# A change to a kernel

A Trainium2 kernel in raw Bass. Each change is traced through the code before it is run; then its result is given, and at the end why.

## The inputs

From the reference program:

~~~python
kernel_name = 'mk_seq_preln_d1_jaxref_r4_b83001'
_drawn_inputs = setup_inputs
def setup_inputs(seed: int=0):
    np.random.seed(seed)
    _w = jnp.asarray
    def _L0_attn_setup():
        import math
        import jax, jax.numpy as jnp
        import numpy as np
        B, T, D = (2, 512, 512)
        NH, NKV = (32, 8)
        HD = D // NH
        key = jax.random.key(seed)
        kx, kq, kk, kv, ko = jax.random.split(key, 5)
        s = 1.0 / math.sqrt(D)
        return {'x': jax.random.normal(kx, (B, T, D), dtype=jnp.float32), 'wq': jax.random.normal(kq, (D, NH * HD), dtype=jnp.float32) * s, 'wk': jax.random.normal(kk, (D, NKV * HD), dtype=jnp.float32) * s, 'wv': jax.random.normal(kv, (D, NKV * HD), dtype=jnp.float32) * s, 'wo': jax.random.normal(ko, (NH * HD, D), dtype=jnp.float32) * s}
    _L0_attn_in = _L0_attn_setup()
    def _L0_ffn_setup():
        import jax, jax.numpy as jnp
        import numpy as np
        B, T, D = (2, 256, 512)
        E, F, K = (64, 128, 4)
        S, HS = (2, 128 * 4)
        key = jax.random.key(seed)
        ks = jax.random.split(key, 9)
        s = 0.02
        f32 = jnp.float32
        return {'x': jax.random.normal(ks[0], (B, T, D), f32), 'router_w': jax.random.normal(ks[1], (D, E), f32) * s, 'router_bias': jnp.zeros((E,), f32), 'wg': jax.random.normal(ks[2], (E, D, F), f32) * s, 'wu': jax.random.normal(ks[3], (E, D, F), f32) * s, 'wd': jax.random.normal(ks[4], (E, F, D), f32) * s, 'swg': jax.random.normal(ks[5], (S, D, HS), f32) * s, 'swu': jax.random.normal(ks[6], (S, D, HS), f32) * s, 'swd': jax.random.normal(ks[7], (S, HS, D), f32) * s}
    _L0_ffn_in = _L0_ffn_setup()
    _d = {'L0_attn_x': _L0_attn_in['x'], 'L0_attn_wq': _L0_attn_in['wq'], 'L0_attn_wk': _L0_attn_in['wk'], 'L0_attn_wv': _L0_attn_in['wv'], 'L0_attn_wo': _L0_attn_in['wo'], 'L0_ffn_router_w': _L0_ffn_in['router_w'], 'L0_ffn_router_bias': _L0_ffn_in['router_bias'], 'L0_ffn_wg': _L0_ffn_in['wg'], 'L0_ffn_wu': _L0_ffn_in['wu'], 'L0_ffn_wd': _L0_ffn_in['wd'], 'L0_ffn_swg': _L0_ffn_in['swg'], 'L0_ffn_swu': _L0_ffn_in['swu'], 'L0_ffn_swd': _L0_ffn_in['swd']}
    _x0 = _d['L0_attn_x']
    _d['L0_attn_x'] = jax.random.normal(jax.random.fold_in(jax.random.key(seed), 1), (2, 1024, 512), dtype=_x0.dtype)
    del _x0
    return _d
def setup_inputs(seed=0):
    import zlib
    import numpy as np
    out = dict(_drawn_inputs(seed))
    spreads = {'L0_ffn_router_bias': (0.0, 0.8)}
    factors = {'L0_ffn_router_w': 4.74, 'L0_ffn_wg': 4.656, 'L0_ffn_wu': 4.544, 'L0_ffn_wd': 4.568}
    for name, (base, spread) in spreads.items():
        noise = np.random.default_rng([zlib.crc32(name.encode()), seed]).standard_normal(out[name].shape)
        drawn = base * np.exp(spread * noise) if base else spread * noise
        out[name] = jnp.asarray(drawn.astype(out[name].dtype))
    for name, factor in factors.items():
        out[name] = (out[name] * factor).astype(out[name].dtype)
    return out
~~~

## The kernel

This version passes the check below. Parts that the changes do not touch are left out, as marked.

~~~python
import concourse.bass as bass
from concourse import mybir
from contextlib import ExitStack
FP32 = mybir.dt.float32
BF16 = mybir.dt.bfloat16
F16 = mybir.dt.float16
U32 = mybir.dt.uint32
ACT = mybir.ActivationFunctionType
ALU = mybir.AluOpType
AXX = mybir.AxisListType.X
P = 128
BATCH, SEQ, D = 2, 1024, 512
NTOK = BATCH * SEQ
NT = NTOK // P
C = D // P
HEADS, KVH, HD = 32, 8, 16
REP = HEADS // KVH
QT = SEQ // P
BANK = 512
E, F, TOPK = 64, 128, 4
HID = 1024
HC = HID // P
SUB = P // 2
LANES = 8
LANE_TILES = -(-((TOPK * NTOK - E) // SUB + E) // LANES)
SLOTS = LANES * LANE_TILES * SUB
JP = LANES // 2
PAIRS = JP * LANE_TILES
EARLY = 2
TABLE_AT = 4 * EARLY - 3
RANKS_AT = 5
STARTS_AT = 6
YK = 3
EPS = 1e-5
NEG = -1e30
X_SCALE, W_SCALE = 16.0, 64.0
Q_PART = [0, 0, 1, 1, 0, 2]
K_PART = [0, 1, 0, 1, 2, 0]
STACK = len(Q_PART) * HD
KROWS = STACK + 2
HALF = SEQ // 2
WIN = SEQ // REP
def steps_of_half(half):
    full, odd = [], []
    for kt in range((half + 1) * HALF // P):
        q = max(kt * P, half * HALF)
        if q % WIN:
            odd.append((kt, q, P))
            q += P
        full += [[(kt, a, WIN, 0)] for a in range(q, (half + 1) * HALF, WIN)]
    pairs = [[(*odd[n], 0), (*odd[n + 1], REP * P)] for n in range(0, len(odd), 2)]
    return full + pairs
STEPS = steps_of_half(0) + steps_of_half(1)
NS = len(STEPS)
NS0 = len(steps_of_half(0))
PIECES = [(qt, lo, min(512, (qt + 1) * P - lo)) for qt in range(QT) for lo in range(0, (qt + 1) * P, 512)]
SIDE = REP * len(PIECES) + 1
LATE = 4
AHEAD = 16
MASKS = sum(x[0][1] == x[0][0] * P for x in STEPS)
TURN_1 = 1
TURN_0 = NS0 + 2
SIDE_BANKS = (4, 5)
SUM_BANKS = (6, 7)
# ... lines 65 to 80 left out
SLOTS_AT = banks_of_slots()
LAST_IN = [max(AHEAD + n for n in range(SIDE) if SLOTS_AT[n][0] == b) for b in SUM_BANKS]
# ... lines 83 to 85 left out
        bank, before = SLOTS_AT[k - AHEAD]
# ... lines 87 to 99 left out
def first_item(k):
    n = k - (SIDE - 1)
    if n < 0:
        return k, SIDE_BANKS[k % 2], 2, (0, 0), k
    return k, SIDE_BANKS[k % 2], 2, (0, 0 if n == LATE else 1), None if n == LATE else n - (n > LATE)
FIRST_ITEMS = [first_item(k) for k in range(SIDE - 1 + AHEAD)]
def wait(eng, sem, value):
    if not (isinstance(value, int) and value <= 0):
        eng.wait_ge(sem, value)
def wait_alone(eng, sem, value, passed):
    eng.wait_ge(sem, value)
    eng.sem_inc(passed, 1)
def build_block(nc, x, wq, wk, wv, wo, router_w, router_bias, wg, wu, wd, swg, swu, swd, out):
    ctx = ExitStack()
    with ctx:
        def sb(name, shape, dt=FP32):
            return ctx.enter_context(nc.sbuf_tensor(name, shape, dt))
        def sem(name):
            return ctx.enter_context(nc.semaphore(name))
        def carve(arena, at, shape, dt=FP32):
            n = 1
            for d in shape[1:]:
                n *= d
            words = n * (2 if dt in (BF16, F16) else 4) // 4
            v = arena[0:shape[0], at:at + words]
            if dt != FP32:
                v = v.bitcast(dt)
            if len(shape) == 3:
                v = v.rearrange("p (a b) -> p a b", a=shape[1])
            if len(shape) == 4:
                v = v.rearrange("p (a b c) -> p a b c", a=shape[1], b=shape[2])
            return v, at + words
        def carve_all(arena, at, *wanted):
            views = []
            for shape, dt in wanted:
                v, at = carve(arena, at, shape, dt)
                views.append(v)
            return views
        qk_parts = nc.dram_tensor("qk_parts", [3, D + KVH * HD, NTOK], BF16)
        xn2_rows = nc.dram_tensor("xn2_rows", [NTOK, D], FP32)
        slot_tokens = nc.dram_tensor("slot_tokens", [SLOTS, 1], U32)
        slot_y = nc.dram_tensor("slot_y", [SLOTS, D], FP32)
        X = sb("X", [P, NT, D])
        XN = sb("XN", [P, NT, D])
        XT = sb("XT", [P, C, NTOK])
        att = sb("att", [P, 14336])
        w_att = sb("w_att", [P, 5120])
# ... lines 147 to 171 left out
        Z = XN[:, :, :].rearrange("p n d -> p (n d)").rearrange("p (b k h e) -> p b k h e", b=BATCH, h=KVH, e=HD)
        YT = XT
        flat_xn = XN[:, :, :].rearrange("p n d -> p (n d)")
        flat_xt = XT[:, :, :].rearrange("p c t -> p (c t)")
        x_hi, x_lo = carve_all(flat_xn, 0, *[([P, C, NTOK], F16)] * 2)
        w_stage, x_turned = carve_all(ring, 0, ([P, 2, C * D], FP32), ([P, 4, C * P], FP32))
        x_turned = x_turned.rearrange("p n (c t) -> p n c t", c=C)
        xn2, = carve_all(w_att, 0, ([P, 4, D], FP32))
        shared_w, swd_s, tmp, mask, cum = carve_all(
            att, 0, ([P, 4, 2 * C * D], F16), ([P, HC, D], FP32), ([P, NT, E], FP32),
            ([P, NT, E], BF16), ([P, NT, E], BF16))
        shared_w = shared_w.rearrange("p n (s d) -> p n s d", s=2 * C)
        hidden, biased, ex, *onehot = carve_all(
            flat_xt, 0, ([P, HC, BANK], FP32), ([P, NT, E], FP32), ([P, NT, E], FP32), *[([P, NT, E], BF16)] * TOPK)
        pos = biased
        row_e = carve(att, 13312, [1, LANES * LANE_TILES], U32)[0]
        silu_s, = carve_all(w_att, 4096, ([P, 2, BANK], FP32))
        up_s, = carve_all(w_att, 2048, ([P, 2, BANK], FP32))
        (tri, ones_b, iota_e, top8, idx8, idxf, part_k, gates, slot_u, tab, tab_t, lmax, counts, start_s, tile_no,
         total_b, tiles_b, iota_c, token_ids, found, code) = carve_all(
            small, 0, ([P, P], BF16), ([P, P], BF16), ([P, E], FP32), ([P, NT, 8], FP32), ([P, NT, 8], U32),
            ([P, NT, 8], FP32), ([P, TOPK, NT], FP32), ([P, TOPK, NT], FP32), ([P, TOPK, NT], U32),
            ([P, P], U32), ([P, PAIRS], U32), ([P, NT], FP32), ([P, 2], FP32), ([P, E], FP32),
            ([P, 2 * LANES], FP32), ([P, E], BF16), ([P, P], BF16), ([P, NTOK // SUB], FP32), ([P, NT], U32),
# ... lines 196 to 202 left out
        PS = ctx.enter_context(nc.psum_tensor("PS", [P, 8 * BANK], FP32))
        def bank(k, n=BANK):
            return PS[:, k * BANK:k * BANK + n]
        x_in = [sem(f"x_in{g}") for g in range(4)]
# ... lines 207 to 240 left out
        masked = sem("masked")
        pv_done = sem("pv_done")
        turn_done = sem("turn_done")
        recip_done = sem("recip_done")
        z_done = sem("z_done")
        yt_done = sem("yt_done")
        shared_in = sem("shared_in")
        x1_done = sem("x1_done")
        ln2_stats = sem("ln2_stats")
        ln2_aggr = sem("ln2_aggr")
        ln2_std = sem("ln2_std")
        ln2_rstd = sem("ln2_rstd")
        wo_done = sem("wo_done")
# ... lines 254 to 261 left out
        stage_in = [sem("stage_in0"), sem("stage_in1")]
# ... lines 263 to 281 left out
        up_copied = sem("up_copied")
        hidden_done = sem("hidden_done")
        down_done = sem("down_done")
        shared_added = sem("shared_added")
# ... lines 286 to 308 left out
        QK_JOBS = (C + 1) * 4
        PARTS_OUT = [C + 3, 3 * (C + 1) + 2]
        STACK_LOADS = 3
        MIX, INNER = jobs.index(("QK", (0, 2))), 4
# ... lines 313 to 326 left out
        def _(sp):
            for g in range(4):
                sp.dma_start(X[:, 4 * g:4 * g + 4, :], x_view[:, 4 * g:4 * g + 4, :]).then_inc(x_in[g], 16)
            def load_stack(q, k, i, b, done, parts=range(len(Q_PART))):
                at = slice(b * SEQ, (b + 1) * SEQ)
                for j in parts:
                    sp.dma_start(q[b][j * HD:(j + 1) * HD, :, :],
                                 qk_parts[Q_PART[j], bass.ds(i * (REP * HD), REP * HD), at]
                                 .rearrange("(r d) t -> d r t", r=REP)).then_inc(done[b], 16)
                    sp.dma_start(k[b][j * HD:(j + 1) * HD, :],
                                 qk_parts[K_PART[j], bass.ds(i * HD + D, HD), at]).then_inc(done[b], 16)
# ... lines 338 to 375 left out
                group(KVH - 1, b, True)
            sp.wait_ge(z_done, 4 * KVH)
            def load_stage(k):
                if k >= 2:
                    sp.wait_ge(w_lo_ready, k - 1)
                sp.dma_start(w_stage[:, k % 2, :].rearrange("p (c n) -> p c n", c=C),
                             (swg, swu)[k // 2][k % 2].rearrange("(c p) n -> p c n", p=P)).then_inc(stage_in[k % 2], 16)
            load_stage(0)
            load_stage(1)
            sp.dma_start(swd_s.rearrange("p (s c) n -> p s c n", s=2), swd.rearrange("s (c p) n -> p s c n", p=P))\
              .then_inc(shared_in, 16)
            for t in range(NT):
                sp.wait_ge(xn2_ready, t + 1)
                sp.dma_start(xn2_rows[t * P:(t + 1) * P, :], xn2[:, t % 4, :]).then_inc(xn2_stored, 16)
                if t in (3, 7):
                    load_stage(2 + t // 4)
            sp.wait_ge(experts_ready, 1)
            sp.dma_start(row_e[0:1, :], code[0:LANE_TILES, :]).then_inc(experts_in, 16)
            sp.wait_ge(table_set, 16 * TOPK * NT)
            for n in range(LANES):
                j, l = n // 2, n % 2
# ... lines 397 to 399 left out
            def load_up(i, j):
                codes = []
                for n in (2 * j, 2 * j + 1):
                    code = sp.value_load(row_e[0:1, bass.ds(i * LANES + n, 1)], min_val=0, max_val=2 * E - 1)
                    e, new = sp.snap(code % E, min_val=0, max_val=E - 1), sp.snap(code // E, min_val=0, max_val=1)
                    codes.append((e, new))
                    wait(sp, e_up, JP * (i - 1) + j + 1)
                    for k, w in enumerate((wg, wu)):
                        sp.dma_start(lane_w[n][:, k, :],
                                     w[bass.ds(e, 1), :, :].rearrange("o (p c) f -> p (o c f)", c=C),
                                     cond=new).then_inc(lane_up_in[n], 16)
                return codes
            def load_down(i, j, codes):
                for n, (e, new) in zip((2 * j, 2 * j + 1), codes):
                    wait(sp, e_down, JP * (i - 1) + j + 1)
                    sp.dma_start(lane_w[n][:, 2, :], wd[bass.ds(e, 1), :, :].rearrange("o f d -> f (o d)"),
                                 cond=new).then_inc(lane_down_in[n], 16)
            def load_pairs(i, first):
                codes = []
                for j in range(JP):
                    if first and j == 2:
                        sp.wait_ge(down_done, 4 * EARLY)
                    codes.append(load_up(i, j))
                    if j:
                        load_down(i, j - 1, codes[j - 1])
                load_down(i, JP - 1, codes[JP - 1])
            sp.wait_ge(experts_in, 16)
            load_pairs(0, True)
            with sp.Fori(1, LANE_TILES) as i:
                load_pairs(i, False)
            for t in range(NT):
                sp.wait_ge(mixed, TOPK * (t + 1))
                if t >= NT - 4:
                    sp.wait_ge(shared_added, t + 1)
                sp.dma_start(out_view[:, t, :], X[:, t, :]).then_inc(stored, 16)
            sp.wait_ge(stored, 16 * NT)
        @block.gpsimd
        def _(pool):
# ... lines 438 to 452 left out
            def load_v(i, b):
                pool.tensor_copy(v_head[b][:, :, 0:HD], v_all[:, b * QT:(b + 1) * QT, bass.ds(i, 1), :]
                                 .rearrange("p t o e -> p t (o e)")).then_inc(v_in[b], 1)
            def divide(i, b, half):
                n = 2 * (BATCH * i + b) + half
                k = HALF // 32
                pool.wait_ge(recip_done, n + 1)
                pool.tensor_tensor(Z[:, b, half * k:(half + 1) * k, bass.ds(i, 1), :].rearrange("p k o e -> p k (o e)"),
                                   turned[:, :].rearrange("p (k f) -> p k f", f=32)[:, :, 0:HD],
                                   recip[:, :].unsqueeze(2).to_broadcast([P, k, HD]), ALU.mult).then_inc(z_done, 1)
            def group(i, b, last):
                g = BATCH * i + b
# ... lines 465 to 512 left out
                .then_inc(consts, 1)
            pool.wait_ge(consts, 12)
            pool.affine_select(out=tile_no[:, LANES:], in_=tile_no[:, LANES:], compare_op=ALU.is_gt, fill=-1.0, base=0,
                               pattern=[[0, LANES]], channel_multiplier=1).then_inc(consts, 1)
            pool.dma_start(slot_tokens.rearrange("(s p) o -> s (p o)", p=P), tab[0:PAIRS, :]).then_inc(table_zero, 16)
            pool.wait_ge(table_zero, 16)
            for n in range(HC):
                pool.wait_ge(silu_done, n + 1)
                pool.wait_ge(up_copied, n + 1)
                pool.tensor_tensor(hidden[:, n, :], silu_s[:, n % 2, :], up_s[:, n % 2, :], ALU.mult)\
                    .then_inc(hidden_done, 1)
            pool.wait_ge(slots_ready, 1)
            for k in range(TOPK):
                for t in range(NT):
                    pool.indirect_dma_start(out=slot_tokens[:, :],
                                            out_offset=bass.IndirectOffsetOnAxis(ap=slot_u[:, k, t:t + 1], axis=0),
                                            in_=token_ids[:, t:t + 1], in_offset=None).then_inc(table_set, 16)
            def gather_tokens(i, j):
                n = JP * i + j
                wait(pool, xg_turned, n - 3)
                pool.tensor_copy(idx[:, j:j + 1], tab_t[:, bass.ds(j * LANE_TILES + i, 1)]).then_inc(idx_set, 1)
                wait_alone(pool, idx_set, n + 1, pool_passed)
                pool.indirect_dma_start(out=xg[:, j, :], out_offset=None, in_=xn2_rows[:, :],
                                        in_offset=bass.IndirectOffsetOnAxis(ap=idx[:, j:j + 1], axis=0))\
                    .then_inc(xg_in[j], 16)
# ... lines 538 to 546 left out
            for t in range(NT):
                if t >= YK:
                    pool.wait_ge(mixed, TOPK * (t - YK + 1))
                for k in range(TOPK):
                    pool.indirect_dma_start(out=yk[:, t % YK, k, :], out_offset=None, in_=slot_y[:, :],
# ... lines 552 to 554 left out
        def _(act):
# ... lines 556 to 566 left out
            def deviation(g):
                act.wait_ge(ln_aggr, g + 1)
                act.activation(std[:, 4 * g:4 * g + 4], mv[:, 4 * g:4 * g + 4, 1], ACT.Sqrt, bias=eps_s[:, :])\
                   .then_inc(ln_std, 1)
            deviation(0)
            qk = 0
            for j, (kind, a) in enumerate(jobs):
                if kind == "T" and a % 4 == 0 and a + 4 < NT:
                    deviation(a // 4 + 1)
                if kind == "T" and a % 2 == 1:
                    act.wait_ge(prep_done, j + 1)
                    act.activation(XT[:, :, a * P:(a + 1) * P], bank(banks[j]).rearrange("p (c t) -> p c t", c=C),
                                   ACT.Copy).then_inc(xt_ready[1], 1)
                if kind == "QK":
                    act.wait_ge(prep_done, j + 1)
                    if qk >= 2:
                        act.wait_ge(parts_out[qk % 2], 16 * (qk // 2))
                    act.activation(stage[:, qk % 2, 0, :], bank(banks[j]), ACT.Copy).then_inc(part_hi, 1)
                    act.wait_ge(part_rest, qk + 1)
                    act.activation(stage[:, qk % 2, 1, :], rest[:, :], ACT.Copy).then_inc(part_mid, 1)
                    qk += 1
            def exps(i):
                for n0 in range(BATCH * NS):
                    n = BATCH * NS * i + n0
                    act.wait_ge(scores_done, n + 1)
                    wait(act, pv_done, n - 3)
                    act.activation(probs[:, n0 % 4, :], PS[:, (n0 % 2) * 2 * BANK:(n0 % 2 + 1) * 2 * BANK], ACT.Exp,
                                   scale=HD ** -0.5).then_inc(exp_done, 1)
            exps(0)
            with act.Fori(1, KVH - 1) as i:
                exps(i)
            exps(KVH - 1)
            for g in range(4):
                act.wait_ge(ln2_aggr, g + 1)
                act.activation(std[:, 4 * g:4 * g + 4], mv[:, 4 * g:4 * g + 4, 1], ACT.Sqrt, bias=eps_s[:, :])\
                   .then_inc(ln2_std, 1)
                act.wait_ge(stage_in[g % 2], 16 * (g // 2 + 1))
                act.activation(shared_w[:, 2 * (g // 2), (g % 2) * C:(g % 2 + 1) * C, :],
                               w_stage[:, g % 2, :].rearrange("p (c n) -> p c n", c=C), ACT.Copy, scale=W_SCALE)\
                   .then_inc(w_hi_ready, 1)
                for t in range(4 * g, 4 * g + 4):
                    act.wait_ge(turn2_done, t + 1)
                    if t >= 4:
                        act.wait_ge(logits_done, t - 3)
                        act.wait_ge(x_lo_ready, t - 3)
                    src = bank(4 + t % 2).rearrange("p (c t) -> p c t", c=C)
                    act.activation(x_turned[:, t % 4, :, :], src, ACT.Copy).then_inc(xt2_ready, 1)
                    act.activation(x_hi[:, :, t * P:(t + 1) * P], src, ACT.Copy, scale=X_SCALE).then_inc(x_hi_ready, 1)
            act.wait_ge(route, 2)
            act.activation(ex[:, :, :], tmp[:, :, :], ACT.Exp).then_inc(ex_ready, 1)
            def shared_silu(g):
                for n in range(HC * g, HC * (g + 1)):
                    act.wait_ge(up_done, n + 1)
                    if n >= 2:
                        act.wait_ge(hidden_done, n - 1)
                    act.activation(silu_s[:, n % 2, :], bank(2 * (n % 2)), ACT.Silu,
                                   scale=1 / (X_SCALE * W_SCALE)).then_inc(silu_done, 1)
                    if g == 0:
                        act.activation(up_s[:, n % 2, :], bank(2 * (n % 2) + 1), ACT.Copy,
                                       scale=1 / (X_SCALE * W_SCALE)).then_inc(up_copied, 1)
            for g in range(EARLY):
                shared_silu(g)
            def turned_tokens(n, k):
                act.wait_ge(xg_turned, n + 1)
                wait(act, e_up, n - 1)
                act.activation(xgt[:, k % 2, :], bank(k % 2), ACT.Copy).then_inc(xgt_ready, 1)
            def silu(n, k):
                act.wait_ge(e_up, n + 1)
                wait(act, e_hidden, n - 1)
                act.activation(sg[:, k % 2, :], bank(2 + k % 2, F), ACT.Silu).then_inc(e_silu, 1)
            def store_y(i, j):
                act.wait_ge(yb_ready, JP * i + j + 1)
                rows = slot_y.rearrange("(j l i q) d -> j l i q d", l=2, i=LANE_TILES, q=SUB)
                for l in range(2):
                    act.dma_start(rows[j, l, bass.ds(i, 1), :, :].rearrange("o q d -> (o q) d"),
                                  yb[l * SUB:(l + 1) * SUB, j % 2, :]).then_inc(yb_stored[j % 2], 16)
            def expert_pairs(i, first, last):
                for j in range(JP):
                    n = JP * i + j
                    if not (last and j == JP - 1):
                        turned_tokens(n + 1, j + 1)
                    silu(n, j)
                    if not (first and j < 3):
                        store_y(i if j == 3 else i - 1, (j + 1) % JP if j < 3 else 0)
# ... lines 651 to 664 left out
        def _(pe):
            def piece(b, k, index, at, before):
                wait(pe, side_read, index + 1 - before)
                qt, lo, n = PIECES[k % len(PIECES)]
                pe.matmul(bank(at, n), q_max[b][0:STACK, k // len(PIECES), qt * P:(qt + 1) * P],
                          k_max[b][0:STACK, lo:lo + n], start=True, stop=True).then_inc(side_done, 1)
            def turn(g, b, index, at, before):
                pe.wait_ge(max_ready, g + 1)
                wait(pe, side_read, index + 1 - before)
                pe.transpose(bank(at, P)[0:REP * QT, :], maxes[b][:, :, :].rearrange("p r t -> p (r t)"),
                             ident[:, :]).then_inc(side_done, 1)
            def side(index, at, before, group, k):
                i, b = group
                if k == 0:
                    pe.wait_ge(max_in[b], 16 * 2 * len(Q_PART) * (i + 1))
                if k is None:
                    turn(BATCH * i + b, b, index, at, before)
                else:
                    piece(b, k, index, at, before)
            def job_read(j):
                kind, a = jobs[j]
                if kind == "T":
                    pe.wait_ge(xt_ready[a % 2], a // 2 + 1)
                elif kind == "QK":
                    pe.wait_ge(part_rest, 1 + sum(k == "QK" for k, _ in jobs[:j]))
                else:
                    pe.wait_ge(v_done, a + 1)
            def inner_item(j, k):
                if k < len(inner[j]):
                    item = inner[j][k]
                    if item[0] < 2:
                        job_read(side_user[item[0]])
                    side(*item)
# ... lines 698 to 741 left out
            def values(i, b, s, last):
# ... lines 743 to 758 left out
                for kt, q0, qn, col in STEPS[s]:
                    for r in range(REP):
                        at = 6 * BANK + q0
                        a = col + r * qn
                        mm = pe.matmul(PS[32 * r:32 * r + 32, at:at + qn], v_head[b][:, kt, :],
                                       probs[:, (NS * b + s) % 4, a:a + qn], start=s in (0, NS0), stop=False,
                                       skip_group_check=True)
                mm.then_inc(pv_done, 1)
            def group(i, b, last):
                for s in range(NS):
# ... lines 769 to 799 left out
            def project(t):
                pe.wait_ge(yt_done, C * (t // QT + 1))
                if t == 0:
                    pe.wait_ge(exp_done, NS * BATCH * KVH)
                if t >= 4:
                    pe.wait_ge(x1_done, t - 3)
                for c in range(C):
                    mm = pe.matmul(bank(t % 4), YT[:, c, t * P:(t + 1) * P], wo_s[:, c, :],
                                   start=(c == 0), stop=(c == C - 1))
                mm.then_inc(wo_done, 1)
            def turn_tokens(t):
                pe.wait_ge(xn2_ready, t + 1)
                if t >= 2:
                    pe.wait_ge(x_hi_ready, t - 1)
                for c in range(C):
                    mm = pe.transpose(PS[:, (4 + t % 2) * BANK + c * P:(4 + t % 2) * BANK + (c + 1) * P],
                                      xn2[:, t % 4, c * P:(c + 1) * P], ident[:, :])
                mm.then_inc(turn2_done, 1)
            def logits(t):
                pe.wait_ge(xt2_ready, t + 1)
                at = 6 * BANK + t * E
                for c in range(C):
                    mm = pe.matmul(PS[:, at:at + E], x_turned[:, t % 4, c, :], router_s[:, c, :],
                                   start=(c == 0), stop=(c == C - 1))
                mm.then_inc(logits_done, 1)
            for g in range(5):
                if g < 4:
# ... lines 827 to 833 left out
            def ranks():
                pe.wait_ge(masks_ready, 1)
                for h in range(2):
                    half = slice(h * NT // 2, (h + 1) * NT // 2)
                    flat = lambda v: v[:, half, :].rearrange("p t e -> p (t e)")
                    pe.matmul(bank(6 + h), tri[:, :], flat(mask), start=True, stop=False)
                    pe.matmul(bank(6 + h), ones_b[:, :], flat(cum), start=False, stop=True)
                pe.matmul(bank(4, 1)[0:E, :], total_b[:, :], ones_b[:, 0:1], start=True, stop=True)\
                  .then_inc(ranks_done, 1)
            def starts():
                pe.wait_ge(tiles_ready, 1)
                pe.matmul(bank(5, E), tiles_b[0:E, :], tri[0:E, 0:E], start=True, stop=True).then_inc(starts_done, 1)
            pe.wait_ge(shared_in, 16)
            pe.wait_ge(x1_done, NT)
            pe.wait_ge(w_lo_ready, 4)
            def shared(g):
                pe.wait_ge(x_lo_ready, 4 * (g + 1))
                for hc in range(HC):
                    n = HC * g + hc
                    if n >= 2:
                        pe.wait_ge(hidden_done, n - 1)
                    s, at = hc // C, (hc % C) * P
                    tokens = slice(g * BANK, (g + 1) * BANK)
                    for k in range(2):
                        for c in range(C):
                            for w, v in ((0, x_hi), (0, x_lo), (1, x_hi)):
                                mm = pe.matmul(bank(2 * (n % 2) + k), shared_w[:, 2 * k + w, C * s + c, at:at + P],
                                               v[:, c, tokens], start=(c == 0 and w == 0 and v is x_hi),
                                               stop=(c == C - 1 and w == 1))
                    mm.then_inc(up_done, 1)
                    if g == 0 and hc == RANKS_AT:
                        ranks()
                    if g == 0 and hc == STARTS_AT:
                        starts()
                if g == 0:
                    pe.wait_ge(experts_ready, 1)
                for t in range(4 * g, 4 * g + 4):
                    if t >= 2:
                        pe.wait_ge(shared_added, t - 1)
                    for hc in range(HC):
                        if t == 4 * g:
                            pe.wait_ge(hidden_done, HC * g + hc + 1)
                        mm = pe.matmul(bank(4 + t % 2), hidden[:, hc, (t % 4) * P:(t % 4 + 1) * P], swd_s[:, hc, :],
                                       start=(hc == 0), stop=(hc == HC - 1))
                    mm.then_inc(down_done, 1)
                    if t == TABLE_AT:
                        pe.wait_ge(table_float, 1)
                        pe.transpose(bank(6, PAIRS), tmp[:, 0:2, :].rearrange("p a b -> p (a b)")[0:PAIRS, :],
                                     ident[0:PAIRS, 0:PAIRS]).then_inc(table_turned, 1)
            for g in range(EARLY):
                shared(g)
            def turn_slots(n, k, i):
                j = k % JP
                pe.wait_ge(xg_in[j], 16 * (i + k // JP + 1))
                wait(pe, xgt_ready, n - 1)
                for c in range(C):
                    mm = pe.transpose(PS[:, (k % 2) * BANK + c * P:(k % 2) * BANK + (c + 1) * P],
                                      xg[:, j, c:D:C], ident[:, :])
                mm.then_inc(xg_turned, 1)
            def expert_up(n, j, i):
                for l in range(2):
                    pe.wait_ge(lane_up_in[2 * j + l], 32 * (i + 1))
                pe.wait_ge(xgt_ready, n + 1)
                wait(pe, e_hidden, n - 1)
                for c in range(C):
                    for l in range(2):
                        at = (2 + j % 2) * BANK
                        mm = pe.matmul(PS[l * SUB:(l + 1) * SUB, at:at + 2 * F],
                                       xgt[:, j % 2, c * P + l * SUB:c * P + (l + 1) * SUB],
                                       lane_w[2 * j + l][:, 0:2, c * F:(c + 1) * F], start=(c == 0), stop=(c == C - 1))
                mm.then_inc(e_up, 1)
            def turn_hidden(n, j):
                pe.wait_ge(e_hidden, n + 1)
                wait(pe, e_turned, n - 1)
                pe.transpose(bank(6 + j % 2, P), ht[:, j % 2, :], ident[:, :]).then_inc(e_turn, 1)
            def expert_down(n, j, i):
                for l in range(2):
                    pe.wait_ge(lane_down_in[2 * j + l], 16 * (i + 1))
                pe.wait_ge(e_turned, n + 1)
                wait(pe, yb_ready, n - 1)
                for l in range(2):
                    mm = pe.matmul(PS[l * SUB:(l + 1) * SUB, (4 + j % 2) * BANK:(5 + j % 2) * BANK],
                                   hg[:, j % 2, l * SUB:(l + 1) * SUB], lane_w[2 * j + l][:, 2, :],
                                   start=True, stop=True)
                mm.then_inc(e_down, 1)
            def expert_pairs(i, first, last):
                for j in range(JP):
                    n = JP * i + j
                    if not (last and j == JP - 1):
                        turn_slots(n + 1, j + 1, i)
                    expert_up(n, j, i)
                    if not (first and j < 1):
                        turn_hidden(n - 1, (j - 1) % JP)
                    if not (first and j < 2):
                        expert_down(n - 2, (j - 2) % JP, i if j >= 2 else i - 1)
# ... lines 929 to 941 left out
        def _(dve):
            def normalise_group(g):
# ... lines 944 to 954 left out
                for t in range(4 * g, 4 * g + 4):
                    dve.tensor_scalar(XN[:, t, :], X[:, t, :], mv[:, t, 0:1], rstd[:, t:t + 1],
                                      ALU.subtract, ALU.mult).then_inc(xn_ready, 1)
            def reduce_piece(b, k, index, at):
                r = k // len(PIECES)
                qt, lo, n = PIECES[k % len(PIECES)]
                src = bank(at, n)
                if lo + n == (qt + 1) * P:
                    wait_alone(dve, side_done, index + 1, dve_passed)
                    dve.tensor_tensor_reduce(out=junk[:, at - SIDE_BANKS[0], 0:n], in0=src, in1=causal[:, BANK - n:],
                                             scale=1.0, scalar=-3e38, op0=ALU.add, op1=ALU.max,
                                             accum_out=maxes[b][:, r, qt:qt + 1]).then_inc(side_read, 1)
                else:
                    dve.wait_ge(side_done, index + 1)
                    dve.reduce_max(max_low[:, r, qt - QT // 2:qt - QT // 2 + 1], src, AXX).then_inc(side_read, 1)
            def turn_rows(g, index, at):
                dve.wait_ge(side_done, index + 1)
                src = bank(at, P)[0:REP * QT, :]
                dve.tensor_scalar(max_rows[:, 0, :], src, -1.0, None, ALU.mult).then_inc(max_hi, 1)
                dve.wait_ge(max_hi, g + 1)
                dve.scalar_tensor_tensor(out=max_rows[:, 1, :], in0=src, scalar=-1.0, in1=max_rows[:, 0, :],
                                         op0=ALU.mult, op1=ALU.subtract).then_inc(side_read, 1)
                dve.wait_ge(side_read, index + 1)
                dve.sem_inc(rows_ready, 1)
            def side(index, at, before, group, k):
                i, b = group
                if k is None:
                    turn_rows(BATCH * i + b, index, at)
                else:
                    reduce_piece(b, k, index, at)
                if k == SIDE - 2:
                    dve.wait_ge(side_read, index + 1)
                    dve.tensor_tensor(maxes[b][:, :, QT // 2:], maxes[b][:, :, QT // 2:], max_low[:, :, :],
                                      ALU.max).then_inc(max_ready, 1)
            def inner_item(j, k):
                if k < len(inner[j + 1]):
                    side(*inner[j + 1][k])
# ... lines 992 to 1021 left out
            def normalise(i, b, half, stage):
                g = BATCH * i + b
                n = 2 * g + half
                t = turned[:, :].rearrange("p (k f) -> p k f", f=32)
                if stage == 0:
                    dve.wait_ge(pv_done, NS * g + (NS if half else NS0))
                    wait(dve, z_done, n)
                    dve.transpose(turned[:, :], bank(6 + half)).then_inc(turn_done, 1)
                if stage == 1:
                    dve.wait_ge(turn_done, n + 1)
                    dve.reciprocal(recip[:, :], t[:, :, HD]).then_inc(recip_done, 1)
# ... lines 1033 to 1054 left out
            def turn_result(b):
                for c in range(C):
                    dve.transpose(YT[:, c, b * SEQ:(b + 1) * SEQ],
                                  Z[:, b, :, 2 * c:2 * c + 2, :].rearrange("p k h e -> p k (h e)")).then_inc(yt_done, 1)
# ... lines 1059 to 1064 left out
            def low_parts(g):
                for t in range(4 * g, 4 * g + 4):
                    at = slice(t * P, (t + 1) * P)
                    dve.wait_ge(x_hi_ready, t + 1)
                    dve.scalar_tensor_tensor(out=x_lo[:, :, at], in0=x_turned[:, t % 4, :, :], scalar=X_SCALE,
                                             in1=x_hi[:, :, at], op0=ALU.mult, op1=ALU.subtract)\
                       .then_inc(x_lo_ready, 1)
            dve.wait_ge(yt_done, 2 * C)
            for g in range(4):
# ... lines 1074 to 1091 left out
                for t in ts:
                    dve.tensor_scalar(xn2[:, t % 4, :], X[:, t, :], mv[:, t, 0:1], rstd[:, t:t + 1],
                                      ALU.subtract, ALU.mult).then_inc(xn2_ready, 1)
                if g:
                    low_parts(g - 1)
# ... lines 1097 to 1104 left out
            def step(ins):
                steps[0] += 1
                ins.then_inc(route, 1)
                dve.wait_ge(route, steps[0])
# ... lines 1109 to 1165 left out
                step(dve.tensor_tensor(tmp[:, :, :], onehot[k][:, :, :], pos[:, :, :], ALU.mult))
                step(dve.tensor_reduce(part_k[:, k, :], tmp[:, :, :], AXX, ALU.add))
            step(dve.tensor_copy(slot_u[:, :, :], part_k[:, :, :]))
            dve.sem_inc(slots_ready, 2)
            def shared_hidden(n):
                dve.wait_ge(silu_done, n + 1)
                dve.scalar_tensor_tensor(out=hidden[:, n % HC, :], in0=bank(2 * (n % 2) + 1),
                                         scalar=1 / (X_SCALE * W_SCALE), in1=silu_s[:, n % 2, :],
                                         op0=ALU.mult, op1=ALU.mult).then_inc(hidden_done, 1)
            def shared_add(t):
                dve.wait_ge(down_done, t + 1)
                dve.tensor_tensor(X[:, t, :], X[:, t, :], bank(4 + t % 2), ALU.add).then_inc(shared_added, 1)
            for g in range(EARLY):
                if g:
                    dve.wait_ge(down_done, 4 * g)
                for n in range(HC * g, HC * (g + 1)) if g else ():
                    shared_hidden(n)
                for t in range(4 * g, 4 * g + 4):
                    shared_add(t)
                    if t == TABLE_AT - 1:
                        dve.wait_ge(table_in, 16 * LANES)
                        flat_tmp = tmp[:, 0:2, :].rearrange("p a b -> p (a b)")
                        dve.tensor_copy(flat_tmp[0:PAIRS, :], tab[0:PAIRS, :]).then_inc(table_float, 1)
                        dve.wait_ge(table_turned, 1)
                        dve.tensor_copy(tab_t[:, :], bank(6, PAIRS)).then_inc(table_ready, 1)
            def expert_hidden(n, j):
                dve.wait_ge(e_silu, n + 1)
                wait(dve, e_turn, n - 1)
                at = (2 + j % 2) * BANK + F
                dve.tensor_tensor(ht[:, j % 2, :], sg[:, j % 2, :], PS[:, at:at + F], ALU.mult).then_inc(e_hidden, 1)
            def hidden_turned(n, j):
                dve.wait_ge(e_turn, n + 1)
                wait(dve, e_down, n - 1)
                dve.tensor_copy(hg[:, j % 2, :], bank(6 + j % 2, P)).then_inc(e_turned, 1)
            def expert_y(n, j, count):
                dve.wait_ge(e_down, n + 1)
                wait(dve, yb_stored[j % 2], 32 * count)
                dve.tensor_copy(yb[:, j % 2, :], bank(4 + j % 2)).then_inc(yb_ready, 1)
            def expert_pairs(i, first, last):
                for j in range(JP):
                    n = JP * i + j
                    expert_hidden(n, j)
                    if not (first and j < 1):
                        hidden_turned(n - 1, (j - 1) % JP)
                    if not (first and j < 2):
                        expert_y(n - 2, (j - 2) % JP, 2 * i + (j - 2) // 2)
# ... lines 1212 to 1218 left out
            def mix(t):
                dve.wait_ge(yk_in[t % YK], 16 * TOPK * (t // YK + 1))
                for k in range(TOPK):
                    if k:
                        dve.wait_ge(mixed, TOPK * t + k)
                    elif t < NT - 4:
                        dve.wait_ge(shared_added, t + 1)
                    dve.scalar_tensor_tensor(out=X[:, t, :], in0=yk[:, t % YK, k, :], scalar=gates[:, k, t:t + 1],
                                             in1=X[:, t, :], op0=ALU.mult, op1=ALU.add).then_inc(mixed, 1)
            for n in range(HC * EARLY, HC * 4):
                if n % HC == 0:
                    dve.wait_ge(down_done, 4 * (n // HC))
                    dve.wait_ge(e_down, PAIRS)
                shared_hidden(n)
                mix(n - HC * EARLY)
                if n % HC == HC - 1:
                    for t in range(4 * (n // HC), 4 * (n // HC) + 4):
                        if t >= NT - 4:
                            dve.wait_ge(mixed, TOPK * (t + 1))
                        shared_add(t)
_INS = ['L0_attn_x', 'L0_attn_wq', 'L0_attn_wk', 'L0_attn_wv', 'L0_attn_wo', 'L0_ffn_router_w', 'L0_ffn_router_bias',
        'L0_ffn_wg', 'L0_ffn_wu', 'L0_ffn_wd', 'L0_ffn_swg', 'L0_ffn_swu', 'L0_ffn_swd']
_OUTS = [((BATCH, SEQ, D), 'float32')]
def kernel(**inputs):
# ... lines 1243 to 1248 left out
    for name in _INS:
        a = _np.ascontiguousarray(inputs[name])
        arrays[f"in_{name}_dram"] = a
        args.append(nc.dram_tensor(f"in_{name}_dram", a.shape, _mybir.dt.from_np(a.dtype), kind="ExternalInput").ap())
    for i, (shape, dtype) in enumerate(_OUTS):
        dt = _mybir.dt.from_np(_np.dtype(dtype))
        args.append(nc.dram_tensor(f"out_{i}_dram", shape, dt, kind="ExternalOutput").ap())
# ... lines 1256 to 1259 left out
~~~

## The check

Each version is built for the chip and then run in the instruction-level simulator with its race detector on. The run must end, and the outputs must be finite and agree with the reference within bounds. A version can fail by a data race, a semaphore race, a deadlock, NaN or inf, wrong values, a read of memory that it has not written, or a refusal by the build. The simulator fills memory that was never written with NaN and refuses most reads of bytes that still belong to an earlier tile. The race detector takes semaphore waits and drains, with what follows from them, as order. Queue order serves between TensorE's matmuls and transposes, except in the row-tile case below; on another engine it does not order a compute instruction's write after an earlier compute instruction's read, whatever the distance. It also counts as data races, when nothing orders them, two engines on one PSUM bank and 32-partition quadrant, reads included; two matmuls from different row tiles of one tiling mode into one bank and quadrant; and two Pool instructions in which different Q7 cores both read or both write the same 16 partitions, the cores being counted from each operand's start partition. A wait on an engine's compute instruction covers its earlier compute instructions. Most reads of SBUF or PSUM bytes last written under another tensor's name are refused, padding included.

## Change 1, to the kernel above

~~~diff
--- before.py
+++ after.py
@@ -177,16 +177,17 @@
         w_stage, x_turned = carve_all(ring, 0, ([P, 2, C * D], FP32), ([P, 4, C * P], FP32))
         x_turned = x_turned.rearrange("p n (c t) -> p n c t", c=C)
         xn2, = carve_all(w_att, 0, ([P, 4, D], FP32))
-        shared_w, swd_s, tmp, mask, cum = carve_all(
-            att, 0, ([P, 4, 2 * C * D], F16), ([P, HC, D], FP32), ([P, NT, E], FP32),
+        shared_w, swd_w, tmp, mask, cum = carve_all(
+            att, 0, ([P, 4, 2 * C * D], F16), ([P, 2, HC * D], F16), ([P, NT, E], FP32),
             ([P, NT, E], BF16), ([P, NT, E], BF16))
         shared_w = shared_w.rearrange("p n (s d) -> p n s d", s=2 * C)
-        hidden, biased, ex, *onehot = carve_all(
-            flat_xt, 0, ([P, HC, BANK], FP32), ([P, NT, E], FP32), ([P, NT, E], FP32), *[([P, NT, E], BF16)] * TOPK)
+        swd_w = swd_w.rearrange("p n (s d) -> p n s d", s=HC)
+        hidden_hi, hidden_lo, biased, ex, *onehot = carve_all(
+            flat_xt, 0, ([P, HC, BANK], F16), ([P, HC, BANK], F16), ([P, NT, E], FP32), ([P, NT, E], FP32), *[([P, NT, E], BF16)] * TOPK)
         pos = biased
         row_e = carve(att, 13312, [1, LANES * LANE_TILES], U32)[0]
         silu_s, = carve_all(w_att, 4096, ([P, 2, BANK], FP32))
-        up_s, = carve_all(w_att, 2048, ([P, 2, BANK], FP32))
+        up_s, hidden = carve_all(w_att, 2048, ([P, 2, BANK], FP32), ([P, 2, BANK], FP32))
         (tri, ones_b, iota_e, top8, idx8, idxf, part_k, gates, slot_u, tab, tab_t, lmax, counts, start_s, tile_no,
          total_b, tiles_b, iota_c, token_ids, found, code) = carve_all(
             small, 0, ([P, P], BF16), ([P, P], BF16), ([P, E], FP32), ([P, NT, 8], FP32), ([P, NT, 8], U32),
@@ -244,7 +245,10 @@
         recip_done = sem("recip_done")
         z_done = sem("z_done")
         yt_done = sem("yt_done")
-        shared_in = sem("shared_in")
+        swd_hi_ready = sem("swd_hi_ready")
+        swd_lo_ready = sem("swd_lo_ready")
+        hidden_hi_done = sem("hidden_hi_done")
+        hidden_lo_done = sem("hidden_lo_done")
         x1_done = sem("x1_done")
         ln2_stats = sem("ln2_stats")
         ln2_aggr = sem("ln2_aggr")
@@ -379,15 +383,14 @@
                 if k >= 2:
                     sp.wait_ge(w_lo_ready, k - 1)
                 sp.dma_start(w_stage[:, k % 2, :].rearrange("p (c n) -> p c n", c=C),
-                             (swg, swu)[k // 2][k % 2].rearrange("(c p) n -> p c n", p=P)).then_inc(stage_in[k % 2], 16)
+                             (swg, swu, swd)[k // 2][k % 2].rearrange("(c p) n -> p c n", p=P))\
+                  .then_inc(stage_in[k % 2], 16)
             load_stage(0)
             load_stage(1)
-            sp.dma_start(swd_s.rearrange("p (s c) n -> p s c n", s=2), swd.rearrange("s (c p) n -> p s c n", p=P))\
-              .then_inc(shared_in, 16)
             for t in range(NT):
                 sp.wait_ge(xn2_ready, t + 1)
                 sp.dma_start(xn2_rows[t * P:(t + 1) * P, :], xn2[:, t % 4, :]).then_inc(xn2_stored, 16)
-                if t in (3, 7):
+                if t % 4 == 3:
                     load_stage(2 + t // 4)
             sp.wait_ge(experts_ready, 1)
             sp.dma_start(row_e[0:1, :], code[0:LANE_TILES, :]).then_inc(experts_in, 16)
@@ -424,6 +427,7 @@
                         load_down(i, j - 1, codes[j - 1])
                 load_down(i, JP - 1, codes[JP - 1])
             sp.wait_ge(experts_in, 16)
+            sp.wait_ge(swd_lo_ready, 2)
             load_pairs(0, True)
             with sp.Fori(1, LANE_TILES) as i:
                 load_pairs(i, False)
@@ -516,11 +520,25 @@
                                pattern=[[0, LANES]], channel_multiplier=1).then_inc(consts, 1)
             pool.dma_start(slot_tokens.rearrange("(s p) o -> s (p o)", p=P), tab[0:PAIRS, :]).then_inc(table_zero, 16)
             pool.wait_ge(table_zero, 16)
+            for k in range(2):
+                pool.wait_ge(swd_hi_ready, k + 1)
+                part = slice(k * C, (k + 1) * C)
+                pool.scalar_tensor_tensor(out=swd_w[:, 1, part, :],
+                                          in0=w_stage[:, k, :].rearrange("p (c n) -> p c n", c=C), scalar=W_SCALE,
+                                          in1=swd_w[:, 0, part, :], op0=ALU.mult, op1=ALU.subtract)\
+                    .then_inc(swd_lo_ready, 1)
+            def hidden_low(n):
+                pool.wait_ge(hidden_hi_done, n + 1)
+                pool.tensor_tensor(hidden_lo[:, n, :], hidden[:, n % 2, :], hidden_hi[:, n, :], ALU.subtract)\
+                    .then_inc(hidden_lo_done, 1)
             for n in range(HC):
                 pool.wait_ge(silu_done, n + 1)
                 pool.wait_ge(up_copied, n + 1)
-                pool.tensor_tensor(hidden[:, n, :], silu_s[:, n % 2, :], up_s[:, n % 2, :], ALU.mult)\
+                pool.tensor_tensor(hidden[:, n % 2, :], silu_s[:, n % 2, :], up_s[:, n % 2, :], ALU.mult)\
                     .then_inc(hidden_done, 1)
+                if n:
+                    hidden_low(n - 1)
+            hidden_low(HC - 1)
             pool.wait_ge(slots_ready, 1)
             for k in range(TOPK):
                 for t in range(NT):
@@ -612,8 +630,15 @@
                     src = bank(4 + t % 2).rearrange("p (c t) -> p c t", c=C)
                     act.activation(x_turned[:, t % 4, :, :], src, ACT.Copy).then_inc(xt2_ready, 1)
                     act.activation(x_hi[:, :, t * P:(t + 1) * P], src, ACT.Copy, scale=X_SCALE).then_inc(x_hi_ready, 1)
+            for k in range(2):
+                act.wait_ge(stage_in[k], 16 * 3)
+                act.activation(swd_w[:, 0, k * C:(k + 1) * C, :], w_stage[:, k, :].rearrange("p (c n) -> p c n", c=C),
+                               ACT.Copy, scale=W_SCALE).then_inc(swd_hi_ready, 1)
             act.wait_ge(route, 2)
             act.activation(ex[:, :, :], tmp[:, :, :], ACT.Exp).then_inc(ex_ready, 1)
+            def hidden_high(n):
+                act.wait_ge(hidden_done, n + 1)
+                act.activation(hidden_hi[:, n % HC, :], hidden[:, n % 2, :], ACT.Copy).then_inc(hidden_hi_done, 1)
             def shared_silu(g):
                 for n in range(HC * g, HC * (g + 1)):
                     act.wait_ge(up_done, n + 1)
@@ -623,7 +648,10 @@
                                    scale=1 / (X_SCALE * W_SCALE)).then_inc(silu_done, 1)
                     if g == 0:
                         act.activation(up_s[:, n % 2, :], bank(2 * (n % 2) + 1), ACT.Copy,
-                                       scale=1 / (X_SCALE * W_SCALE)).then_inc(up_copied, 1)
+                                       scale=1 / W_SCALE).then_inc(up_copied, 1)
+                    if n > HC * g:
+                        hidden_high(n - 1)
+                hidden_high(HC * (g + 1) - 1)
             for g in range(EARLY):
                 shared_silu(g)
             def turned_tokens(n, k):
@@ -843,7 +871,6 @@
             def starts():
                 pe.wait_ge(tiles_ready, 1)
                 pe.matmul(bank(5, E), tiles_b[0:E, :], tri[0:E, 0:E], start=True, stop=True).then_inc(starts_done, 1)
-            pe.wait_ge(shared_in, 16)
             pe.wait_ge(x1_done, NT)
             pe.wait_ge(w_lo_ready, 4)
             def shared(g):
@@ -867,14 +894,17 @@
                         starts()
                 if g == 0:
                     pe.wait_ge(experts_ready, 1)
+                    pe.wait_ge(swd_lo_ready, 2)
                 for t in range(4 * g, 4 * g + 4):
                     if t >= 2:
                         pe.wait_ge(shared_added, t - 1)
                     for hc in range(HC):
                         if t == 4 * g:
-                            pe.wait_ge(hidden_done, HC * g + hc + 1)
-                        mm = pe.matmul(bank(4 + t % 2), hidden[:, hc, (t % 4) * P:(t % 4 + 1) * P], swd_s[:, hc, :],
-                                       start=(hc == 0), stop=(hc == HC - 1))
+                            pe.wait_ge(hidden_lo_done, HC * g + hc + 1)
+                        for w, v in ((0, hidden_hi), (0, hidden_lo), (1, hidden_hi)):
+                            mm = pe.matmul(bank(4 + t % 2), v[:, hc, (t % 4) * P:(t % 4 + 1) * P], swd_w[:, w, hc, :],
+                                           start=(hc == 0 and w == 0 and v is hidden_hi),
+                                           stop=(hc == HC - 1 and w == 1))
                     mm.then_inc(down_done, 1)
                     if t == TABLE_AT:
                         pe.wait_ge(table_float, 1)
@@ -1169,17 +1199,25 @@
             dve.sem_inc(slots_ready, 2)
             def shared_hidden(n):
                 dve.wait_ge(silu_done, n + 1)
-                dve.scalar_tensor_tensor(out=hidden[:, n % HC, :], in0=bank(2 * (n % 2) + 1),
-                                         scalar=1 / (X_SCALE * W_SCALE), in1=silu_s[:, n % 2, :],
-                                         op0=ALU.mult, op1=ALU.mult).then_inc(hidden_done, 1)
+                dve.scalar_tensor_tensor(out=hidden[:, n % 2, :], in0=bank(2 * (n % 2) + 1), scalar=1 / W_SCALE,
+                                         in1=silu_s[:, n % 2, :], op0=ALU.mult, op1=ALU.mult).then_inc(hidden_done, 1)
+            def hidden_low(n):
+                dve.wait_ge(hidden_hi_done, n + 1)
+                dve.tensor_tensor(hidden_lo[:, n % HC, :], hidden[:, n % 2, :], hidden_hi[:, n % HC, :], ALU.subtract)\
+                   .then_inc(hidden_lo_done, 1)
             def shared_add(t):
                 dve.wait_ge(down_done, t + 1)
-                dve.tensor_tensor(X[:, t, :], X[:, t, :], bank(4 + t % 2), ALU.add).then_inc(shared_added, 1)
+                dve.scalar_tensor_tensor(out=X[:, t, :], in0=bank(4 + t % 2), scalar=1 / (X_SCALE * W_SCALE),
+                                         in1=X[:, t, :], op0=ALU.mult, op1=ALU.add).then_inc(shared_added, 1)
             for g in range(EARLY):
                 if g:
                     dve.wait_ge(down_done, 4 * g)
                 for n in range(HC * g, HC * (g + 1)) if g else ():
                     shared_hidden(n)
+                    if n > HC * g:
+                        hidden_low(n - 1)
+                if g:
+                    hidden_low(HC * (g + 1) - 1)
                 for t in range(4 * g, 4 * g + 4):
                     shared_add(t)
                     if t == TABLE_AT - 1:
@@ -1230,8 +1268,11 @@
                     dve.wait_ge(down_done, 4 * (n // HC))
                     dve.wait_ge(e_down, PAIRS)
                 shared_hidden(n)
+                if n % HC:
+                    hidden_low(n - 1)
                 mix(n - HC * EARLY)
                 if n % HC == HC - 1:
+                    hidden_low(n)
                     for t in range(4 * (n // HC), 4 * (n // HC) + 4):
                         if t >= NT - 4:
                             dve.wait_ge(mixed, TOPK * (t + 1))
~~~

### Trace

1. The hunks in order:
   - Carving: `swd_s` becomes `swd_w` (F16 high and low). `hidden` becomes `hidden_hi` and `hidden_lo` in `flat_xt`, plus a two-slot fp32 `hidden` in `w_att` at 3072.
   - Semaphores: `shared_in` goes; `swd_hi_ready`, `swd_lo_ready`, `hidden_hi_done`, `hidden_lo_done` come.
   - SP: `swd` passes through `w_stage` as stages 4 and 5; the direct DMA goes; `load_pairs` waits for `swd_lo_ready` 2.
   - Pool: makes the low part of `swd_w`; its group-0 loop writes `hidden[:, n % 2, :]` and calls `hidden_low`.
   - ACT: makes the high part of `swd_w`, adds `hidden_high`, changes the scale of `up_s`.
   - PE: drops the `shared_in` wait, waits for the new semaphores, runs three matmuls per `hc` into banks 4 and 5.
   - DVE: two-slot `hidden`, `hidden_low`, and a rescaling `shared_add`.

2. Do the carved sizes move later views? `swd_w` is 2 x 4096 F16, 4096 words, as the fp32 `swd_s` was, so `tmp` stays at 12288. `hidden_hi` and `hidden_lo` take 2048 words each, 4096 together, so `biased` stays put. In `w_att`, `up_s` covers 2048 to 3072, `hidden` 3072 to 4096, and `silu_s` starts at 4096. These printed views do not overlap. Views in lines 147 to 171 are left out.

3. Stage loads: `t % 4 == 3` gives k = 2, 3, 4, 5 at t = 3, 7, 11, 15, with waits `w_lo_ready` 1, 2, 3, 4. `(swg, swu, swd)[k // 2]` gives `swd[0]` and `swd[1]` for k = 4 and 5. Each half of `stage_in` reaches 48, which matches `16 * 3`. Slot 0 is refilled after low part 3, which is stage 2's, and slot 1 after stage 3's. Could the refill circle with ACT's exponentials? That needs stage 3's low part to wait on `ex_ready`; its code is left out. In the printed lines PE asks for `w_lo_ready` 4 before `shared(0)`, and no cycle appears.

4. `swd_w` itself: ACT waits for 48, writes the high half and increments `swd_hi_ready`. Pool waits for that count, reads the same stage and writes the low half. PE waits for `swd_lo_ready` 2 before the first down matmul, which covers both halves by transitivity. Row block `k * C + c` agrees with `hc`. All operands are in SBUF, so Pool's lack of a PSUM port is not touched. SP's new wait keeps loads of expert weights behind these reads of `w_stage`.

5. Scales: PSUM holds 16 * 64 * u; `1 / W_SCALE` leaves 16u, and the gate is unscaled, so `hidden` is 16 times the product. Times 64 W, the down result is 1024 times too large, and `shared_add` multiplies by 1/1024. Both producers, `up_s` and DVE's `shared_hidden`, use the same scale. The start flag is set once, at hc = 0 with w = 0 and `hidden_hi`; later matmuls accumulate, and stop comes at hc = 7 with w = 1.

6. Group-0 progress. ACT n = 0: silu 0, `up_s` 0. Pool: hidden 0, `hidden_done` 1. ACT n = 1: silu 1, `up_s` 1, then `hidden_high(0)` on `hidden_done` 1. Pool: hidden 1, then `hidden_low(0)` on `hidden_hi_done` 1. ACT n = 2 needs `hidden_done` 1 and `up_done` 3. At n = 7 ACT closes with `hidden_high(7)` on `hidden_done` 8, and Pool with `hidden_low(7)`. No cycle is found here.

7. Is a slot of `hidden` free when rewritten? Pool's order is hidden 0 (slot 0), hidden 1 (slot 1), `hidden_low(0)` reading slot 0, hidden 2 writing slot 0. ACT's reader, `hidden_high(0)`, is issued before silu 2, so Pool's `silu_done` 3 covers it. Pool's own reader is `hidden_low(0)`, immediately before hidden 2.

8. Which wait could cover that read? Pool waits for `silu_done` 3 and `up_copied` 3. Those come from ACT, which waited for `up_done` 3 and `hidden_done` 1 and 2. `hidden_done` 2 belongs to hidden 1, issued before `hidden_low(0)`, so it covers nothing after itself. Of Pool's semaphores, PE's up matmuls wait only on `hidden_done`. The read's own increment, `hidden_lo_done` 1, is first awaited by PE at t = 0, after the whole up loop. No wait leads from the read of slot 0 to its overwriting.

9. Does Pool's program order supply it? By the check, queue order outside TensorE does not order a write after an earlier read, whatever the distance. The Trainium skill's GPSIMD page likewise says that completion does not hold back the next Pool instruction; its concrete hazard concerns different cores, while here each core keeps its own partitions. The check's rule still leaves this pair unordered, so it is a data race at n = 2. It repeats at n = 3 in slot 1 and on to n = 7.

10. The same pattern on DVE for group 1: hidden 8 (slot 0), hidden 9 (slot 1), `hidden_low(8)` reading slot 0, hidden 10 writing slot 0. The wait is `silu_done` 11, which follows `hidden_high(8)` but not `hidden_low(8)`. `hidden_lo_done` 9 is awaited only by PE's down matmuls later. Here too the write is unordered after the read.

11. The tail differs: `mix` sits after `hidden_low(n - 1)`, and its k = 1 to 3 wait on `mixed` values incremented by DVE instructions issued later than that read. Such a wait covers earlier DVE work, so within a group the next `shared_hidden` is ordered. Group-boundary rewrites of `hidden_hi` and `hidden_lo` are held by `down_done` 4g ahead of the next `shared_hidden`, and ACT's `hidden_high` follows `hidden_done`.

12. Forecast: arithmetic, sizes, stage loading and accumulation look sound. The fault first met is Pool overwriting `hidden` slot 0 at n = 2 with no wait after its own `hidden_low(0)` read; it does not depend on the schedule, since no ordering exists. DVE's group 1 repeats it. A data race report is expected, with some doubt over left-out lines.

Verdict before the run: it fails with a data race (chance of passing: 8 in 100).

### Result

The version was refused by the build.

~~~text
ValueError: I-1236: Engine Pool is invalid for TensorScalarPtr instruction. Must be DVE. A scalar_tensor_tensor runs only on the Vector engine (DVE), and the compiler refuses the program. Use nc.vector.scalar_tensor_tensor
  line 1297, in kernel: build_block(nc, *args)
  line 440, in build_block: @block.gpsimd
  line 526, in _: pool.scalar_tensor_tensor(out=swd_w[:, 1, part, :],
~~~

## Trying a fix

The build names `pool.scalar_tensor_tensor(out=swd_w[:, 1, part, :],`: the instruction exists only on DVE. The change put the low half of `swd_w` on Pool; step 4 checked its waits and memories but not its engine. No other printed Pool line uses that instruction. The repair here forms `W_SCALE * w - hi` on DVE and still raises `swd_lo_ready` to 2. Just after `slots_ready` suits: that is ahead of `shared_add(0)`, whose `down_done` needs PE past `swd_lo_ready` 2.

Behind this refusal stands the race of steps 7 to 10: `hidden` slots are rewritten without a wait on `hidden_low`'s read. Product n reuses the slot that `hidden_low(n - 2)` read, so both producers need `hidden_lo_done` n - 1.

~~~diff
--- before.py
+++ after.py
@@ -521,11 +521,4 @@
             pool.dma_start(slot_tokens.rearrange("(s p) o -> s (p o)", p=P), tab[0:PAIRS, :]).then_inc(table_zero, 16)
             pool.wait_ge(table_zero, 16)
-            for k in range(2):
-                pool.wait_ge(swd_hi_ready, k + 1)
-                part = slice(k * C, (k + 1) * C)
-                pool.scalar_tensor_tensor(out=swd_w[:, 1, part, :],
-                                          in0=w_stage[:, k, :].rearrange("p (c n) -> p c n", c=C), scalar=W_SCALE,
-                                          in1=swd_w[:, 0, part, :], op0=ALU.mult, op1=ALU.subtract)\
-                    .then_inc(swd_lo_ready, 1)
             def hidden_low(n):
                 pool.wait_ge(hidden_hi_done, n + 1)
@@ -535,4 +528,5 @@
                 pool.wait_ge(silu_done, n + 1)
                 pool.wait_ge(up_copied, n + 1)
+                wait(pool, hidden_lo_done, n - 1)
                 pool.tensor_tensor(hidden[:, n % 2, :], silu_s[:, n % 2, :], up_s[:, n % 2, :], ALU.mult)\
                     .then_inc(hidden_done, 1)
@@ -1198,6 +1192,14 @@
             step(dve.tensor_copy(slot_u[:, :, :], part_k[:, :, :]))
             dve.sem_inc(slots_ready, 2)
+            for k in range(2):
+                dve.wait_ge(swd_hi_ready, k + 1)
+                part = slice(k * C, (k + 1) * C)
+                dve.scalar_tensor_tensor(out=swd_w[:, 1, part, :],
+                                         in0=w_stage[:, k, :].rearrange("p (c n) -> p c n", c=C), scalar=W_SCALE,
+                                         in1=swd_w[:, 0, part, :], op0=ALU.mult, op1=ALU.subtract)\
+                   .then_inc(swd_lo_ready, 1)
             def shared_hidden(n):
                 dve.wait_ge(silu_done, n + 1)
+                wait(dve, hidden_lo_done, n - 1)
                 dve.scalar_tensor_tensor(out=hidden[:, n % 2, :], in0=bank(2 * (n % 2) + 1), scalar=1 / W_SCALE,
                                          in1=silu_s[:, n % 2, :], op0=ALU.mult, op1=ALU.mult).then_inc(hidden_done, 1)
~~~

DVE accepts this instruction, and the old consumers of `swd_lo_ready` keep their counts. ACT makes both high halves before its exponentials, so DVE's wait should close no cycle. Each `hidden_low(n - 2)` is issued before product n, so the added waits can be met and order every slot's reuse. The remaining risk is left-out code: views in `w_att` that may overlap `hidden` during the expert phase, and the place where `w_lo_ready` rises. A pass is more likely than not. Chance of passing: 68 in 100.

The patched version failed with a data race.

~~~text
RaceCondition: Single-core race (core 0)
WRITE(w_att) without proper synchronization with prior op READ(w_att) that updates yb_stored0 to 1520, but this WRITE only waited on yb_stored0 >= 1504. The prior op is SDMA packets on HWDGE queue of Activation (qActDynamicHW) engines 0,1,2,3,4,5,6,7,8,9,10,11,12,13,14,15 (#201 on engine 0).
Prior Instruction I-2671 : ACT DMACopy wait:S[yb_ready]>=95 out=[dt.float32@slot_y_set+3899392:[[512, 64], [1, 512]]] in=[dt.float32@w_att_set+3072:[[5120, 64], [1, 512]]] queue=qActDynamicHW mode=Copy oob_is_err=True cce_op=AluOpType.bypass single_packet=False ant_dge_precooked=False  update:S[yb_stored0]+=16
[cut]
~~~

### A second try, on top of the first

The build refusal is gone; another fault that it hid now shows, one left by the change's carving. In the message `yb_ready` 95 marks pair 94's store: 94 % 4 is 2, so `j % 2` is 0. It reads `w_att` from word 3072 and lifts `yb_stored0` from 1504 to 1520, the first of two lane stores. The change placed `hidden` at 3072 to 4096, over `yb`. The writer's name is cut; likely it is DVE's `shared_hidden(16)`. Before it DVE waits for `e_down`, and `expert_y` of pair 94 waited only for 32 * 47 = 1504.

PAIRS is 96, 48 per slot, so each semaphore ends at 1536. DVE must await both ends before the tail's products; slot 1 likely overlaps likewise. Waiting keeps the carving, and left-out views make another place uncertain.

~~~diff
--- before.py
+++ after.py
@@ -1270,4 +1270,6 @@
                     dve.wait_ge(down_done, 4 * (n // HC))
                     dve.wait_ge(e_down, PAIRS)
+                    for k in range(2):
+                        dve.wait_ge(yb_stored[k], 32 * (PAIRS // 2))
                 shared_hidden(n)
                 if n % HC:
~~~

At 1536 all stores from that `yb` slot have landed, so both slots of `hidden` are free. In the other direction `down_done` 8 follows `hidden_lo_done` 16, hence every group-1 read of `hidden` precedes the first `yb` write. A deadlock would need ACT's last stores behind its tail SiLUs; `mix(0)` likely needs those stores already. What remains is another left-out overlap in `w_att` or a later fault in the tail. Chance of passing: 82 in 100.

The patched version passed the check.

The pass confirms both patches together for this check (no chip run); the `hidden_lo_done` waits were not tested alone. The patch cures the faults shown and keeps the carving. It orders slightly more than needed: "DVE must await both ends before the tail's products" is too strong, as product 16 writes only `hidden` slot 0. The call of `expert_y` for pair 94 and `yb`'s slot 1 rest on left-out lines.

## Why change 1 failed

The rule, stated by the message, is that a scalar_tensor_tensor runs only on DVE; data, waits and shapes play no part, and the refusal precedes any simulation. The second rule: a compute engine may rewrite the source of a DMA on ACT's queue, as here, only once a wait covers that DMA's completion. The old `hidden` lay in `flat_xt`, clear of `yb` in `w_att`.

On a chip. The build refuses this version, so no program exists and nothing reaches a chip.

The trace in hindsight. Step 4 went wrong in having Pool write the low half of `swd_w`. It says "All operands are in SBUF, so Pool's lack of a PSUM port is not touched." That tests the memory of the operands; the engine's legality for the instruction itself was assumed. The printed code gave a hint: before the change, every printed `scalar_tensor_tensor` is issued on `dve`, while Pool's printed elementwise work is `tensor_copy`, `tensor_tensor` and `affine_select`.

Step 2 compared only the printed views of `w_att`, as it said. The first try's run showed a view there that the change's `hidden` overlaps. Step 11 looked in the tail only at the reads that the change itself adds, so it did not meet the stores from `yb`.

Steps 8 to 10 named another fault, the rewriting of a `hidden` slot after its own `hidden_low` read. By the check's stated rule that pair is unordered in the printed lines, but no run shows it: the build stopped first, and the patched version has waits on `hidden_lo_done`. Step 8 has one slip that leaves its conclusion standing: ACT issues `hidden_high(1)`, which waits for `hidden_done` 2, only after silu 2 and `up_s` 2, so `silu_done` 3 and `up_copied` 3 rest on `hidden_done` 1 alone. Step 12 ranked that race first, although a build refusal precedes it.

To carry over. When a change adds a compute instruction to an engine's program, check that the engine accepts that kind of instruction as well as its operands' memories. When a change moves a buffer, check every other user of the new place too, DMAs that still read it included.
